# A change to a kernel

A Trainium2 kernel in Tile. Each change is traced through the code before it is run; then its result is given, and at the end why.

## The inputs

From the reference program:

~~~python
kernel_name = 'mk_xattn_ffn_d1_seqx_r4_6fd75a'
~~~

The reference program's inputs, by name, type and shape:

~~~text
x: float32 [1, 2048, 256]
ctx_1024: float32 [1, 1601, 256]
mask_BxS2_bk0: bool [1, 1601]
L0_xattn_ln_x_g: float32 [256]
L0_xattn_ln_x_b: float32 [256]
L0_xattn_ln_l_g: float32 [256]
L0_xattn_ln_l_b: float32 [256]
L0_xattn_q_gamma: float32 [64]
L0_xattn_k_gamma: float32 [64]
L0_xattn_W_q: float32 [256, 256]
L0_xattn_W_kv: float32 [256, 512]
L0_xattn_W_out: float32 [256, 256]
L0_xattn_b_out: float32 [256]
L0_ffn_w1: float32 [1024, 256]
L0_ffn_conv_w: float32 [1024, 1, 3]
L0_ffn_conv_b: float32 [1024]
L0_ffn_w2: float32 [256, 1024]
~~~

## The kernel

This version passes the check below.

~~~python
from contextlib import ExitStack
import concourse.bass as bass
import concourse.tile as tile
from concourse import mybir
from concourse.bass import ts
from concourse.masks import make_identity
from concourse._compat import with_exitstack
F32 = mybir.dt.float32
BF16 = mybir.dt.bfloat16
U8 = mybir.dt.uint8
AF = mybir.ActivationFunctionType
ALU = mybir.AluOpType
AX = mybir.AxisListType
PSUM = bass.MemoryType.PSUM
P = 128
FMAX = 3.4028234663852886e38
MAGIC = 12582912.0
LN_EPS = 1e-5
RMS_EPS = 1e-8
QUANT_EPS = 1e-5
@with_exitstack
def kernel_body(
    ctx: ExitStack,
    tc: tile.TileContext,
    x: bass.AP,
    latent_ctx: bass.AP,
    mask: bass.AP,
    ln_x_g: bass.AP,
    ln_x_b: bass.AP,
    ln_l_g: bass.AP,
    ln_l_b: bass.AP,
    q_gamma: bass.AP,
    k_gamma: bass.AP,
    w_q: bass.AP,
    w_kv: bass.AP,
    w_out: bass.AP,
    b_out: bass.AP,
    w1: bass.AP,
    conv_w: bass.AP,
    conv_b: bass.AP,
    w2: bass.AP,
    out: bass.AP,
):
    nc = tc.nc
    _, NL, D = x.shape
    NX = latent_ctx.shape[1]
    DH = q_gamma.shape[0]
    H = D // DH
    NPAIR = H * DH // P
    ND = D // P
    HID = w1.shape[0]
    NH = HID // P
    NQB = NL // P
    G = 256
    QPG = G // P
    NG = NL // G
    QW = 512
    NU = NL // QW
    NSUB = QW // P
    assert QW == 512 and NSUB * D == NPAIR * QW
    assert D == 256 and NPAIR == 2 and NL % 512 == 0
    x_t = x.rearrange("o (n p) d -> p (o n) d", p=P)
    out_t = out.rearrange("o (n p) d -> p (o n) d", p=P)
    NCB = (NX + P - 1) // P
    NLB = NL // P
    NKB = NCB + NLB
    NK = NKB * P
    const = ctx.enter_context(tc.tile_pool(name="const", bufs=1))
    sm = ctx.enter_context(tc.tile_pool(name="sm", bufs=4))
    ident = const.tile([P, P], F32, name="ident")
    make_identity(nc, ident)
    ident16 = const.tile([P, P], BF16, name="ident16")
    nc.vector.tensor_copy(ident16, ident)
    ones = const.tile([P, P], F32, name="ones")
    nc.gpsimd.memset(ones, 1.0)
    ones16 = const.tile([P, P], BF16, name="ones16")
    nc.vector.memset(ones16, 1.0)
    neg_half = const.tile([P, 2 * H], F32, name="neg_half")
    nc.gpsimd.memset(neg_half, -0.5)
    def inverse_root(x, floor, op, rows, shape, gpsimd=nc.gpsimd):
        gpsimd.tensor_scalar(x, x, floor, None, op)
        e = neg_half[:rows, : shape[-1]] if len(shape) == 1 else neg_half[
            :rows, : shape[0] * shape[1]
        ].rearrange("p (a b) -> p a b", a=shape[0])
        gpsimd.tensor_tensor(x, x, e, ALU.pow)
    wo_sb = const.tile([P, ND, D], F32, name="wo_sb")
    bo_sb = const.tile([P, D], F32, name="bo_sb")
    w1T = const.tile([P, ND, HID], BF16, name="w1T")
    w2T = const.tile([P, NH, D], BF16, name="w2T")
    cw_sb = const.tile([P, NH, 3], F32, name="cw_sb")
    cb_sb = const.tile([P, NH], F32, name="cb_sb")
    w_mean = const.tile([P, 2], F32, name="w_mean")
    maskc = const.tile([P, NCB], F32, name="maskc")
    xq_all = const.tile([P, ND, NL + 2], BF16, name="xq_all")
    units1 = const.tile([P, NQB], F32, name="units1")
    for edge in (0, NL + 1):
        nc.gpsimd.memset(xq_all[:, :, edge : edge + 1], 0.0)
    q_un = [const.tile([P, NPAIR * QW], F32, name=f"q_un{g}") for g in range(NU)]
    qT = [t.rearrange("p (j q) -> p j q", j=NPAIR) for t in q_un]
    x1 = [q_un[qb // NSUB].rearrange("p (s d) -> p s d", d=D)[:, qb % NSUB, :] for qb in range(NQB)]
    NC = QW // 32
    sel = const.tile([P, NC], F32, name="sel")
    nc.vector.tensor_copy(sel, ident[:, 0:NC])
    for base in (32, 80, 112):
        nc.vector.tensor_tensor(sel, sel, ident[:, base : base + NC], ALU.add)
    second = const.tile([P, 1], F32, name="second")
    nc.vector.memset(second, 0.0)
    for base in (32, 96):
        nc.vector.memset(second[base : base + 32, :], -1.0)
    att = ExitStack()
    keys = att.enter_context(tc.tile_pool(name="keys", bufs=1))
    kT = keys.tile([P, NPAIR, NK], F32, name="kT")
    v_sb = keys.tile([P, NKB, D], F32, name="v_sb")
    if NX % P:
        nc.gpsimd.memset(kT[:, :, NX : NCB * P], 0.0)
        nc.gpsimd.memset(v_sb[:, NCB - 1, :], 0.0)
    ring = att.enter_context(tc.tile_pool(name="ring", bufs=NCB + 1))
    mxp = att.enter_context(tc.tile_pool(name="mxp", bufs=1))
    ps_1 = ctx.enter_context(tc.tile_pool(name="ps_1", bufs=1, space=PSUM))
    ps_b = att.enter_context(tc.tile_pool(name="ps_b", bufs=3, space=PSUM))
    ps_o = att.enter_context(tc.tile_pool(name="ps_o", bufs=1, space=PSUM))
    def big(name):
        return ps_b.tile([P, 2, 512], F32, tag="big", name=name)
    def bank(name, shape, dtype=F32):
        return ps_1.tile(shape, dtype, tag="bank", name=name)
    def halves(hh):
        return slice(hh * DH, (hh + 1) * DH)
    class InOrder:
        def __init__(self, engine):
            self.engine = engine
        def __getattr__(self, name):
            def call(*args, **kwargs):
                return tc.keep_in_program_order(getattr(self.engine, name)(*args, **kwargs))
            return call
    tensor, vector = InOrder(nc.tensor), InOrder(nc.vector)
    scalar, gpsimd = InOrder(nc.scalar), InOrder(nc.gpsimd)
    units = [(g, pr) for g in range(NU) for pr in range(NPAIR)]
    mxs, staged = {}, {}
    def raw_scores(u, j, st, start=True, tensor=tensor):
        g, pr = units[u]
        for hh in range(2):
            tensor.matmul(
                st[:, hh, :], kT[halves(hh), pr, ts(j, P)], qT[g][halves(hh), pr, :],
                start=start, stop=True,
            )
    def look_ahead(u, j):
        free = u == 0
        if u not in mxs:
            mxs[u] = mxp.tile([P, 2, NC, NKB], F32, tag="mxs", name="mxs")
        st = big("sa")
        raw_scores(u, j, st, tensor=nc.tensor if free else tensor)
        yield
        if j < NCB:
            sg = ring.tile([P, 2, QW], F32, tag="sg", name="sg")
            (nc.scalar if free else scalar).activation(
                sg, st, AF.Identity, bias=maskc[:, j : j + 1]
            )
            staged[u, j] = st = sg
        yield
        (nc.vector if free else vector).tensor_reduce(
            mxs[u][:, :, :, j], st.rearrange("p h (c i) -> p h c i", i=32), AX.X, ALU.max,
            apply_transpose=True,
        )
        yield
    with tc.tile_pool(name="pro", bufs=1, side="right") as pro, tc.tile_pool(
        name="pw", bufs=2, side="right"
    ) as pw:
        groups = [(True, a, 4, P) for a in range(0, NL, 512)]
        for a in range(0, NX, 512):
            n = min(512, NX - a)
            groups.append((False, a, n // P, P) if n >= P else (False, a, 1, n))
        order = [0] + list(range(NL // 512, len(groups))) + list(range(1, NL // 512))
        groups = [groups[i] for i in order]
        toks = {}
        def load(i):
            latent, t0, nb, rows = groups[i]
            t = pw.tile([P, 4, D], F32, tag="tok", name="tok", bufs=3)
            if latent:
                nc.sync.dma_start(t, x_t[:, t0 // P : t0 // P + 4, :])
            else:
                nc.sync.dma_start(
                    t[:rows, :nb, :],
                    latent_ctx[0, t0 : t0 + nb * rows, :].rearrange("(b p) d -> p b d", p=rows),
                )
            toks[i] = t
        load(0)
        load(1)
        def column(name, src):
            t = pro.tile([P, ND], F32, name=name)
            nc.scalar.dma_start(t, src.rearrange("(c p) -> p c", p=P))
            return t
        def head_column(name, src):
            t = pro.tile([P, 1], F32, name=name)
            for i in range(P // DH):
                nc.scalar.dma_start(t[i * DH : (i + 1) * DH, :], src.rearrange("(d o) -> d o", o=1))
            return t
        lg, lb = column("lg", ln_l_g), column("lb", ln_l_b)
        wkv_sb = pro.tile([P, ND, 2 * D], F32, name="wkv_sb")
        nc.scalar.dma_start(wkv_sb, w_kv.rearrange("(c p) o -> p c o", p=P))
        wq_sb = pro.tile([P, ND, D], F32, name="wq_sb")
        nc.scalar.dma_start(wq_sb, w_q.rearrange("(c p) o -> p c o", p=P))
        kg, qg = head_column("kg", k_gamma), head_column("qg", q_gamma)
        xg, xb = column("xg", ln_x_g), column("xb", ln_x_b)
        mask8c = pro.tile([P, NCB], U8, name="mask8c")
        nc.gpsimd.memset(mask8c, 0)
        full = NX // P
        nc.scalar.dma_start(mask8c[:, :full], mask[0, : full * P].rearrange("(j p) -> p j", p=P))
        if NX % P:
            nc.scalar.dma_start(
                mask8c[: NX % P, full : full + 1], mask[0, full * P :].rearrange("(p o) -> p o", o=1)
            )
        nc.sync.dma_start(wo_sb, w_out.rearrange("(c p) o -> p c o", p=P))
        nc.sync.dma_start(bo_sb, b_out.rearrange("(o d) -> o d", o=1).to_broadcast([P, D]))
        nc.sync.dma_start(cw_sb, conv_w.rearrange("(c p) o k -> p c (o k)", p=P))
        nc.sync.dma_start(cb_sb, conv_b.rearrange("(c p) -> p c", p=P))
        def normalize(i):
            latent, _, nb, rows = groups[i]
            t = toks[i]
            st = pw.tile([P, 4, 6], F32, tag="st", name="st")
            mv = pw.tile([P, 4, 2], F32, tag="mv", name="mv")
            rs = pw.tile([P, 4], F32, tag="rs", name="rs")
            for b in range(nb):
                nc.vector.bn_stats(st[:rows, b, :], t[:rows, b, :])
                nc.vector.bn_aggr(mv[:rows, b, :], st[:rows, b, :])
            r, v = rs[:rows, :nb], mv[:rows, :nb, 1]
            if latent:
                nc.vector.tensor_scalar(r, v, 1.0 + LN_EPS, None, ALU.mult)
                inverse_root(r, LN_EPS * LN_EPS, ALU.add, rows, (nb,))
            else:
                nc.vector.tensor_copy(r, v)
                inverse_root(r, LN_EPS, ALU.add, rows, (nb,))
            for b in range(nb):
                nc.vector.tensor_scalar(
                    t[:rows, b, :], t[:rows, b, :], mv[:rows, b, 0:1], rs[:rows, b : b + 1],
                    ALU.subtract, ALU.mult,
                )
        feats = {}
        def to_features(i):
            latent, _, nb, rows = groups[i]
            g, b_ = (lg, lb) if latent else (xg, xb)
            n = nb * rows
            t = toks.pop(i)
            feats[i] = pw.tile([P, ND, 512], F32, tag="feat", name="feat")
            tp = big("tp")
            for c in range(ND):
                for b in range(nb):
                    nc.tensor.transpose(
                        tp[:, c, b * rows : (b + 1) * rows], t[:rows, b, ts(c, P)],
                        ident[:rows, :rows],
                    )
                nc.scalar.activation(
                    feats[i][:, c, :n], tp[:, c, :n], AF.Identity,
                    bias=b_[:, c : c + 1], scale=g[:, c : c + 1],
                )
        later = []
        def head_norm(src, nb, rows, gamma, dst, then):
            raw = pw.tile([P, 2, D], F32, tag="raw", name="raw", bufs=4)
            sq = pw.tile([P, 2, D], F32, tag="sq", name="sq")
            ss = pw.tile([P, 2, H], F32, tag="ss", name="ss", bufs=4)
            nc.scalar.activation(sq[:rows, :nb, :], src, AF.Square, scale=DH ** -0.5)
            nc.scalar.copy(raw[:rows, :nb, :], src)
            nc.vector.tensor_reduce(
                ss[:rows, :nb, :], sq[:rows, :nb, :].rearrange("p b (h d) -> p b h d", d=DH),
                AX.X, ALU.add,
            )
            s = ss[:rows, :nb, :]
            inverse_root(s, RMS_EPS * RMS_EPS, ALU.max, rows, (nb, H))
            def finish():
                nn = pw.tile([P, 2, D], F32, tag="nn", name="nn")
                nc.vector.tensor_tensor(
                    nn[:rows, :nb, :].rearrange("p b (h d) -> p b h d", d=DH),
                    raw[:rows, :nb, :].rearrange("p b (h d) -> p b h d", d=DH),
                    s.unsqueeze(3).to_broadcast([rows, nb, H, DH]), ALU.mult,
                )
                tp = ps_o.tile([P, NPAIR, 2 * P], F32, tag="ot", name="tph")
                for b in range(nb):
                    for j in range(NPAIR):
                        nc.tensor.transpose(
                            tp[:, j, b * rows : (b + 1) * rows], nn[:rows, b, ts(j, P)],
                            ident[:rows, :rows],
                        )
                nc.scalar.activation(dst, tp[:, :, : nb * rows], AF.Copy, scale=gamma)
                then()
            later.append(finish)
        ready = []
        def project_kv(j, nb, rows, feat, c0):
            kv = big("kv")
            for b in range(nb):
                for c in range(ND):
                    nc.tensor.matmul(
                        kv[:rows, b, :], feat[:, c, c0 + b * rows : c0 + (b + 1) * rows],
                        wkv_sb[:, c, :], start=(c == 0), stop=(c == ND - 1),
                    )
            nc.scalar.copy(v_sb[:rows, j : j + nb, :], kv[:rows, :nb, D:])
            head_norm(
                kv[:rows, :nb, :D], nb, rows, kg, kT[:, :, j * P : j * P + nb * rows],
                lambda: ready.extend(range(j, j + nb)),
            )
        def project_q(qb, feat, c0):
            qp = bank("qp", [P, 2, D])
            for b in range(2):
                for c in range(ND):
                    nc.tensor.matmul(
                        qp[:, b, :], feat[:, c, c0 + b * P : c0 + (b + 1) * P], wq_sb[:, c, :],
                        start=(c == 0), stop=(c == ND - 1),
                    )
            g, s = divmod(qb, NSUB)
            head_norm(qp, 2, P, qg, qT[g][:, :, s * P : (s + 2) * P], lambda: None)
        def parts(i):
            latent, t0, nb, rows = groups[i]
            feat = feats.pop(i)
            if latent:
                for b in range(0, nb, 2):
                    yield lambda b=b: project_q(t0 // P + b, feat, b * P)
            for b in range(0, nb, 2):
                n = min(2, nb - b)
                j = t0 // P + b + (NCB if latent else 0)
                yield lambda j=j, n=n, b=b: project_kv(j, n, rows, feat, b * P)
        normalize(0)
        nc.vector.tensor_scalar(qg, qg, DH ** -0.5, None, ALU.mult)
        to_features(0)
        normalize(1)
        nc.vector.tensor_scalar(maskc, mask8c, FMAX, -FMAX, ALU.mult, ALU.add)
        for i in range(len(groups)):
            if i + 2 < len(groups):
                load(i + 2)
            for n, part in enumerate(parts(i)):
                part()
                if n == 0 and i + 1 < len(groups):
                    to_features(i + 1)
                    if i + 2 < len(groups):
                        normalize(i + 2)
                if len(later) > 2:
                    later.pop(0)()
                for _ in range(min(2, len(ready))):
                    list(look_ahead(0, ready.pop(0)))
        while later or ready:
            if later:
                later.pop(0)()
            if ready:
                list(look_ahead(0, ready.pop(0)))
    plan = {}
    def at(k, call, first=False):
        calls = plan.setdefault(k, [])
        calls.insert(0 if first else len(calls), call)
    def quant_scales(amax, n, vector=nc.vector):
        vector.tensor_scalar(amax, amax, QUANT_EPS, None, ALU.max)
        sc = sm.tile([P, QPG], F32, tag="qsc", name="qsc")
        vector.reciprocal(sc[:, :n], amax)
        vector.tensor_scalar(sc[:, :n], sc[:, :n], 127.0, None, ALU.mult)
        return sc
    def product_units(amax, i):
        vector.tensor_scalar(amax, amax, w_mean[:, i : i + 1], 1.0 / 127.0, ALU.mult, ALU.mult)
    def as_rows(cols, n):
        cm = sm.tile([P, QPG, P], F32, tag="cm", name="cm", bufs=2)
        for i in range(n):
            gpsimd.tensor_scalar(cm[:, i, :], ones, cols[:, i : i + 1], None, ALU.mult)
        return cm
    def repeat_rows(tp, cm):
        for i in range(QPG):
            tensor.transpose(tp[:, i, :], cm[:, i, :], ident)
    wk = ctx.enter_context(tc.tile_pool(name="wk", bufs=1, side="right"))
    ptp = ctx.enter_context(tc.tile_pool(name="ptp", bufs=5, side="right"))
    acp = ctx.enter_context(tc.tile_pool(name="acp", bufs=2, side="right"))
    with att:
        shifts = {}
        def column_maxima(u):
            m1 = sm.tile([P, 2 * NC], F32, tag="m1", name="m1", bufs=2)
            vector.tensor_reduce(
                m1, mxs.pop(u).rearrange("p h c j -> p (h c) j"), AX.X, ALU.max
            )
            m4 = sm.tile([P, 4, 2 * NC], F32, tag="m4", name="m4", bufs=2)
            vector.tensor_copy(m4, m1.unsqueeze(1).to_broadcast([P, 4, 2 * NC]))
            return m4
        def transpose_maxima(m4):
            tp = big("tpm")[:, 0, :P]
            tensor.transpose(tp, m4.rearrange("p a b -> p (a b)"), ident)
            return tp
        def row_maxima(tp):
            nm = sm.tile([P, 32], F32, tag="nm", name="nm", bufs=2)
            vector.tensor_reduce(
                nm, tp.rearrange("p (a i) -> p i a", a=4), AX.X, ALU.max, negate=True
            )
            hi = sm.tile([P, 32], BF16, tag="hi", name="hi", bufs=2)
            scalar.copy(hi, nm)
            return nm, hi
        def place_maxima(nm, hi):
            val = sm.tile([P, 32], F32, tag="val", name="val", bufs=2)
            vector.scalar_tensor_tensor(val, hi, second, nm, ALU.mult, ALU.add)
            rows = wk.tile([P, NC, 32], BF16, tag="rows", name="rows", bufs=2)
            vector.tensor_tensor(
                rows, val.unsqueeze(1).to_broadcast([P, NC, 32]),
                sel.unsqueeze(2).to_broadcast([P, NC, 32]), ALU.mult,
            )
            return rows.rearrange("p c i -> p (c i)")
        def shift(st, rows, stop):
            for hh in range(2):
                tensor.matmul(
                    st[:, hh, :], ones16[halves(hh), :], rows[halves(hh), :], start=True, stop=stop
                )
        def spread_shift(u, rows):
            st = big("sh")
            shift(st, rows, True)
            nb = wk.tile([P, 2, QW], F32, tag="nb", name="nb")
            scalar.copy(nb, st)
            shifts[u] = (rows, nb)
        def subtract(u, j):
            gpsimd.tensor_tensor(staged[u, j], staged[u, j], shifts[u][1], ALU.add)
        def again(u, j):
            st = big("st")
            shift(st, shifts[u][0], False)
            raw_scores(u, j, st, start=False)
            staged[u, j] = st
        def exponential(u, j):
            pt = ptp.tile([P, 2, QW], F32, tag="pt", name="pt")
            scalar.activation(pt, staged.pop((u, j)), AF.Exp)
            return pt
        def attend(u, j, pt, ot, first, last):
            g, pr = units[u]
            for hh in range(2):
                h = 2 * pr + hh
                tensor.matmul(
                    ot[halves(hh), :], v_sb[:, j, h * DH : (h + 1) * DH], pt[:, hh, :],
                    start=first, stop=last,
                )
        def by_vector(u, b, n):
            if b == NB - 1:
                return n == 1
            return n == 1 and (b % 3 == 1 or (u == len(units) - 1 and b > 0))
        def add_up(u, b, n, pt, sums):
            acc = sums[n % 2]
            if by_vector(u, b, n):
                vector.tensor_tensor(acc, acc, pt, ALU.add)
            elif b == NB - 1:
                gpsimd.tensor_tensor(acc, acc, pt, ALU.add)
            elif b == 0:
                gpsimd.dma_start(acc, pt)
            else:
                gpsimd.dma_start(acc, pt, accum_op=ALU.add)
        def finish_unit(k, ot, sums, dst):
            vector.tensor_copy(dst, ot)
            box = {}
            acc, acd = sums
            def join():
                gpsimd.tensor_tensor(acc, acc, acd, ALU.add)
            def denominators():
                box["dn"] = bank("dn", [P, QW])
                for hh in range(2):
                    tensor.matmul(
                        box["dn"][halves(hh), :], ones[:, :DH], acc[:, hh, :],
                        start=True, stop=True,
                    )
            def divide():
                vector.reciprocal(box["dn"], box["dn"])
                vector.tensor_tensor(dst, dst, box["dn"], ALU.mult)
            for n, call in ((0, join), (1, denominators), (2, divide)):
                at(k + n, call)
        def finish_block(k, qb, oT, sub):
            box = {}
            def project_out():
                box["po"] = bank("po", [P, D])
                for c in range(ND):
                    tensor.matmul(
                        box["po"], oT[:, c, ts(sub, P)], wo_sb[:, c, :],
                        start=(c == 0), stop=(c == ND - 1),
                    )
            def residual():
                vector.tensor_tensor(x1[qb], box["po"], x1[qb], ALU.add)
                st = sm.tile([P, 6], F32, tag="st3", name="st3")
                box["mv"] = sm.tile([P, 2], F32, tag="mv3", name="mv3")
                vector.bn_stats(st, x1[qb])
                vector.bn_aggr(box["mv"], st)
            def inverse_deviation():
                inverse_root(box["mv"][:, 1:2], LN_EPS, ALU.add, P, (1,), gpsimd)
            def normalize():
                box["y"] = wk.tile([P, D], F32, tag="y", name="y")
                vector.tensor_scalar(
                    box["y"], x1[qb], box["mv"][:, 0:1], box["mv"][:, 1:2], ALU.subtract, ALU.mult
                )
                vector.tensor_reduce(
                    units1[:, qb : qb + 1], box["y"], AX.X, ALU.max, apply_absolute_value=True
                )
                box["sc"] = quant_scales(units1[:, qb : qb + 1], 1, vector)
            def quantize():
                vector.tensor_scalar(box["y"], box["y"], box["sc"][:, 0:1], None, ALU.mult)
                box["yq"] = wk.tile([P, D], BF16, tag="yq", name="yq", bufs=2)
                vector.tensor_scalar(box["yq"], box["y"], MAGIC, -MAGIC, ALU.add, ALU.add)
            def transpose():
                box["tp"] = bank("tpq", [P, ND, P], BF16)
                for c in range(ND):
                    tensor.transpose(box["tp"][:, c, :], box["yq"][:, ts(c, P)], ident16)
            def spread():
                t0 = 1 + qb * P
                scalar.copy(xq_all[:, :, t0 : t0 + P], box["tp"])
            def bias():
                gpsimd.tensor_tensor(x1[qb], x1[qb], bo_sb, ALU.add)
            for n, call in (
                (-1, bias), (0, project_out), (1, residual), (1, inverse_deviation), (2, normalize),
                (3, quantize), (3, transpose), (4, spread),
            ):
                at(k + n, call, call in (residual, spread))
        def quantize_weight(src, i):
            w_sb, box = [], {}
            def load():
                for k in range(2):
                    t = ring.tile([P, 2 * QW], F32, tag="sg", name="w_sb")
                    nc.sync.dma_start(t.rearrange("p (a d) -> p a d", d=src.shape[2]), src[:, k])
                    w_sb.append(t)
            def sums():
                box["part"] = sm.tile([P, 2], F32, tag="part", name="part")
                for k in range(2):
                    vector.tensor_reduce(
                        box["part"][:, k : k + 1], w_sb[k], AX.X, ALU.add,
                        apply_absolute_value=True,
                    )
            def total():
                box["tot"] = bank("tot", [P, 1])
                for k in range(2):
                    tensor.matmul(
                        box["tot"], ones, box["part"][:, k : k + 1], start=(k == 0), stop=(k == 1)
                    )
            def mean():
                wm = w_mean[:, i : i + 1]
                vector.tensor_scalar(
                    wm, box["tot"], 1.0 / (D * HID), QUANT_EPS, ALU.mult, ALU.max
                )
                box["wr"] = sm.tile([P, 1], F32, tag="wr", name="wr")
                vector.reciprocal(box["wr"], wm)
                box["wi"] = ring.tile([P, 4 * QW], BF16, tag="sg", name="wi")
            def part(k):
                f = w_sb[k]
                vector.tensor_scalar(f, f, box["wr"], MAGIC, ALU.mult, ALU.add)
                vector.tensor_scalar(f, f, MAGIC + 1.0, MAGIC - 1.0, ALU.min, ALU.max)
                vector.tensor_scalar(box["wi"][:, ts(k, 2 * QW)], f, -MAGIC, None, ALU.add)
            return box, load, [sums, total, mean, lambda: part(0), lambda: part(1)]
        def transpose_w1(box, c):
            wi = box["wi"].rearrange("p (a d) -> p a d", a=NH)
            tp = bank("tw1", [P, HID], BF16)
            for a in range(NH):
                tensor.transpose(tp[:, ts(a, P)], wi[:, a, ts(c, P)], ident16)
            scalar.copy(w1T[:, c, :], tp)
        def transpose_w2(box, hf):
            wi = box["wi"].rearrange("p (a d) -> p a d", a=ND)
            tp = bank("tw2", [P, NH // 2, D], BF16)
            for i in range(NH // 2):
                for a in range(ND):
                    tensor.transpose(
                        tp[:, i, ts(a, P)], wi[:, a, ts(hf * (NH // 2) + i, P)], ident16
                    )
            scalar.copy(w2T[:, ts(hf, NH // 2), :], tp)
        def weight_tasks(k):
            box1, load1, rest1 = quantize_weight(w1.rearrange("(k a p) d -> p k a d", p=P, k=2), 0)
            box2, load2, rest2 = quantize_weight(w2.rearrange("(k a p) d -> p k a d", p=P, k=2), 1)
            calls = [load1, load2, *rest1[:2], *rest2[:1], rest1[2], rest2[1], *rest1[3:], *rest2[2:]]
            calls += [lambda c=c: transpose_w1(box1, c) for c in range(ND)]
            calls += [lambda c=c: transpose_w2(box2, c) for c in range(2)]
            for n, call in enumerate(calls):
                at(k + n // 2, call)
        assert NKB == 29 and NCB == 13
        beats = [[NCB + i, i] for i in range(NCB)] + [list(range(2 * NCB, NKB))]
        NB = len(beats)
        AHEAD = NCB - 2
        early = [[0, 1, 2]] + [[i + 2] for i in range(1, AHEAD)]
        latents = iter(range(NCB, NKB))
        for i in range(1, AHEAD):
            early[i] += [next(latents) for _ in range(1 if i in (2, 5, 7, 10) else 2)]
        assert next(latents, None) is None
        pts = {}
        def unit_beat(k):
            u, b = divmod(k, NB)
            return (u, b, beats[b]) if u < len(units) else (u, b, [])
        def subtract_all(k):
            u, _, blocks = unit_beat(k)
            for j in blocks:
                if j < NCB:
                    subtract(u, j)
        spread_shift(0, place_maxima(*row_maxima(transpose_maxima(column_maxima(0)))))
        subtract_all(0)
        subtract_all(1)
        for j in beats[0]:
            if j >= NCB:
                again(0, j)
            pts[0, j] = exponential(0, j)
        oT = mx = ot = sums = None
        for k in range(len(units) * NB):
            u, b, blocks = unit_beat(k)
            v, _, following = unit_beat(k + 1)
            g, pr = units[u]
            ahead = u + 1 < len(units)
            if b == 0:
                if pr == 0:
                    oT = wk.tile([P, NPAIR, QW], F32, tag="oT", name="oT")
                ot = ps_o.tile([P, QW], F32, tag="ot", name="ot")
                sums = [acp.tile([P, 2, QW], F32, tag=t, name=t) for t in ("acc", "acd")]
                if not ahead:
                    weight_tasks(k + 4)
            pieces = plan.pop(k, [])
            for n, j in enumerate(blocks):
                if not by_vector(u, b, n):
                    add_up(u, b, n, pts[u, j], sums)
            if ahead and b == AHEAD:
                mx = column_maxima(u + 1)
            for j in following:
                if j < NCB:
                    pts[v, j] = exponential(v, j)
            looks = [look_ahead(u + 1, j) for j in early[b]] if ahead and b < AHEAD else []
            for n in range(max(1, len(looks))):
                for part in looks[n : n + 1]:
                    list(part)
                if n == 0:
                    for j in following:
                        if j >= NCB:
                            again(v, j)
                            pts[v, j] = exponential(v, j)
            if ahead and b == AHEAD + 1:
                spread_shift(u + 1, mx)
            for call in pieces:
                call()
            for n, j in enumerate(blocks):
                attend(u, j, pts[u, j], ot, (b, n) == (0, 0), (b, n) == (NB - 1, len(blocks) - 1))
            for n, j in enumerate(blocks):
                if by_vector(u, b, n):
                    add_up(u, b, n, pts[u, j], sums)
                del pts[u, j]
            if ahead and b == AHEAD:
                mx = place_maxima(*row_maxima(transpose_maxima(mx)))
            subtract_all(k + 2)
            if b == NB - 1:
                finish_unit(k + 1, ot, sums, oT[:, pr, :])
                if pr == NPAIR - 1:
                    nc.sync.dma_start(
                        q_un[g].rearrange("p (s d) -> p s d", d=D), x_t[:, ts(g, NSUB), :]
                    )
                    for sub in range(NSUB):
                        finish_block(k + 5 + 2 * sub, g * NSUB + sub, oT, sub)
    fp = ctx.enter_context(tc.tile_pool(name="fp", bufs=2))
    ps_h = ctx.enter_context(tc.tile_pool(name="ps_h", bufs=2, space=PSUM))
    ps_f = ctx.enter_context(tc.tile_pool(name="ps_f", bufs=2, space=PSUM))
    ps_y = ctx.enter_context(tc.tile_pool(name="ps_y", bufs=1, space=PSUM))
    ib_all = fp.tile([P, NL + 2], F32, name="ib_all", bufs=1)
    for edge in (0, NL + 1):
        nc.gpsimd.memset(ib_all[:, edge : edge + 1], 0.0)
    NP = NH // 2
    groups_ = [{} for _ in range(NG)]
    chunk = {}
    def small(name):
        return ps_f.tile([P, QPG, P], F32, tag="small", name=name)
    def unit_rows(g):
        cols = units1[:, g * QPG : (g + 1) * QPG]
        product_units(cols, 0)
        groups_[g]["cm"] = as_rows(cols, QPG)
    def unit_spread(g):
        tb = small("tpu")
        repeat_rows(tb, groups_[g].pop("cm"))
        scalar.copy(ib_all[:, 1 + g * G : 1 + (g + 1) * G], tb.rearrange("p i t -> p (i t)"))
    def hidden(s):
        g, c = s // NP, s % NP * 2
        ph = ps_h.tile([P, 2, 512], F32, tag="ph", name="ph")
        for j in range(2):
            for k in range(ND):
                tensor.matmul(
                    ph[:, j, : G + 2], w1T[:, k, ts(c + j, P)],
                    xq_all[:, k, g * G : g * G + G + 2], start=(k == 0), stop=(k == ND - 1),
                )
        chunk[s] = {"ph": ph}
    def dequantize(s):
        t0 = s // NP * G
        h = fp.tile([P, 2, G + 2], F32, tag="h", name="h", bufs=3)
        vector.tensor_tensor(
            h, chunk[s].pop("ph")[:, :, : G + 2],
            ib_all[:, t0 : t0 + G + 2].unsqueeze(1).to_broadcast([P, 2, G + 2]), ALU.mult,
        )
        chunk[s]["h"] = h
    def taps(s):
        g, c = s // NP, s % NP * 2
        if c == 0:
            groups_[g]["t"] = fp.tile([P, NH, G], F32, tag="t", name="t", bufs=3)
        t, h = groups_[g]["t"], chunk[s]["h"]
        side = fp.tile([P, 2, G], F32, tag="side", name="side", bufs=3)
        for j in range(2):
            scalar.activation(
                t[:, c + j, :], h[:, j, 1 : G + 1], AF.Identity,
                bias=cb_sb[:, c + j : c + j + 1], scale=cw_sb[:, c + j, 1:2],
            )
            scalar.activation(side[:, j, :], h[:, j, 0:G], AF.Copy, scale=cw_sb[:, c + j, 0:1])
        chunk[s]["side"] = side
    def last_tap(s):
        g, c = s // NP, s % NP * 2
        t, h, side = groups_[g]["t"], chunk[s]["h"], chunk[s]["side"]
        for j in range(2):
            vector.scalar_tensor_tensor(
                t[:, c + j, :], h[:, j, 2 : G + 2], cw_sb[:, c + j, 2:3], t[:, c + j, :],
                ALU.mult, ALU.add,
            )
        gpsimd.tensor_tensor(side, side, t[:, c : c + 2, :], ALU.add)
    def silu(s):
        g, c = s // NP, s % NP * 2
        scalar.activation(groups_[g]["t"][:, c : c + 2, :], chunk.pop(s)["side"], AF.Silu)
    def magnitudes(g):
        b = groups_[g]
        b["m"] = fp.tile([P, G], F32, tag="m", name="m")
        vector.tensor_reduce(
            b["m"], b["t"].rearrange("p c t -> p t c"), AX.X, ALU.max, apply_absolute_value=True
        )
    def columns(g):
        b = groups_[g]
        b["tp"] = small("tpa")
        for i in range(QPG):
            tensor.transpose(b["tp"][:, i, :], b["m"][:, ts(i, P)], ident)
    def scales(g):
        b = groups_[g]
        b["unit"] = sm.tile([P, QPG], F32, tag="am2", name="am2")
        vector.tensor_reduce(b["unit"], b.pop("tp"), AX.X, ALU.max)
        sc = quant_scales(b["unit"], QPG, vector)
        b["cm"] = as_rows(sc, QPG)
        product_units(b["unit"], 1)
    def scales_spread(g):
        b = groups_[g]
        b["tb"] = small("tpb")
        repeat_rows(b["tb"], b.pop("cm"))
    def rounding(g, c):
        b = groups_[g]
        half = b["t"][:, ts(c, NH // 2), :]
        vector.tensor_tensor(
            half, half,
            b["tb"].rearrange("p i t -> p (i t)").unsqueeze(1).to_broadcast([P, NH // 2, G]),
            ALU.mult,
        )
        if c == 0:
            b["hq"] = fp.tile([P, NH, G], BF16, tag="hq", name="hq")
        vector.tensor_scalar(
            b["hq"][:, ts(c, NH // 2), :], half, MAGIC, -MAGIC, ALU.add, ALU.add
        )
    def product(g):
        b = groups_[g]
        b["py"] = ps_y.tile([P, QPG, D], F32, tag="py", name="py")
        for i in range(QPG):
            for c in range(NH):
                tensor.matmul(
                    b["py"][:, i, :], b["hq"][:, c, ts(i, P)], w2T[:, c, :],
                    start=(c == 0), stop=(c == NH - 1),
                )
    def residual_out(g):
        b = groups_[g]
        for i in range(QPG):
            qb = g * QPG + i
            res = fp.tile([P, D], F32, tag="res", name="res", bufs=3)
            vector.scalar_tensor_tensor(
                res, b["py"][:, i, :], b["unit"][:, i : i + 1], x1[qb], ALU.mult, ALU.add
            )
            nc.sync.dma_start(out_t[:, qb, :], res)
    later_pieces = {
        6: (magnitudes,), 7: (columns, scales),
        8: (scales_spread, lambda g: rounding(g, 0)), 9: (lambda g: rounding(g, 1),),
        10: (product,), 11: (residual_out,),
    }
    last = NG * NP
    def slot(s):
        if s == 0:
            unit_spread(0)
            unit_spread(1)
            hidden(0)
        if 0 <= s - 2 < last:
            silu(s - 2)
        if s < last:
            dequantize(s)
            taps(s)
        if s % NP == 3 and s // NP + 2 < NG:
            unit_rows(s // NP + 2)
        if 0 <= s - 1 < last:
            last_tap(s - 1)
        for g in range(NG):
            for call in later_pieces.get(s - g * NP, ()):
                call(g)
            if g > 1 and s == (g - 2) * NP + 3:
                unit_spread(g)
        if s + 1 < last:
            hidden(s + 1)
    unit_rows(0)
    unit_rows(1)
    for s in range(last + NP + 4):
        for call in plan.pop(len(units) * NB + s, []):
            call()
        slot(s)
    assert not plan
_INS = [
    'x', 'ctx_1024', 'mask_BxS2_bk0',
    'L0_xattn_ln_x_g', 'L0_xattn_ln_x_b', 'L0_xattn_ln_l_g', 'L0_xattn_ln_l_b',
    'L0_xattn_q_gamma', 'L0_xattn_k_gamma', 'L0_xattn_W_q', 'L0_xattn_W_kv', 'L0_xattn_W_out',
    'L0_xattn_b_out', 'L0_ffn_w1', 'L0_ffn_conv_w', 'L0_ffn_conv_b', 'L0_ffn_w2',
]
_OUTS = [((1, 2048, 256), 'float32')]
def kernel(**inputs):
    import numpy as _np
    import concourse.bacc as _bacc
    import concourse.tile as _tile
    from concourse import mybir as _mybir
    from concourse.bass_utils import run_bass_kernel_spmd as _run
    nc = _bacc.Bacc("TRN2", target_bir_lowering=False, num_devices=1)
    arrays, args = {}, []
    for name in _INS:
        a = _np.ascontiguousarray(inputs[name])
        arrays[f"in_{name}_dram"] = a
        args.append(nc.dram_tensor(f"in_{name}_dram", a.shape, _mybir.dt.from_np(a.dtype), kind="ExternalInput").ap())
    for i, (shape, dtype) in enumerate(_OUTS):
        dt = _mybir.dt.from_np(_np.dtype(dtype))
        args.append(nc.dram_tensor(f"out_{i}_dram", shape, dt, kind="ExternalOutput").ap())
    with _tile.TileContext(nc) as tc:
        kernel_body(tc, *args)
    r = _run(nc, [arrays], core_ids=[0])
    got = tuple(r.results[0][f"out_{i}_dram"] for i in range(len(_OUTS)))
    return got[0]
~~~

## The check

Each version is built for the chip and then run in the instruction-level simulator with its race detector on. The run must end, and the outputs must be finite and agree with the reference within bounds. A version can fail by a data race, a semaphore race, a deadlock, NaN or inf, wrong values, a read of memory that it has not written, or a refusal by the build. The simulator fills memory that was never written with NaN and refuses most reads of bytes that still belong to an earlier tile. Tile gives a tile its slot at its first write; tiles of one tag take their slots in the order in which the code first writes them, while other ready work may be reordered; a deadlock over slots is found when the kernel is built. The race detector takes semaphore waits and drains, with what follows from them, as order. Queue order serves between TensorE's matmuls and transposes, except in the row-tile case below; on another engine it does not order a compute instruction's write after an earlier compute instruction's read, whatever the distance. It also counts as data races, when nothing orders them, two engines on one PSUM bank and 32-partition quadrant, reads included; two matmuls from different row tiles of one tiling mode into one bank and quadrant; and two Pool instructions in which different Q7 cores both read or both write the same 16 partitions, the cores being counted from each operand's start partition. A wait on an engine's compute instruction covers its earlier compute instructions. Most reads of SBUF or PSUM bytes last written under another tensor's name are refused, padding included.

## Change 1, to the kernel above

~~~diff
--- before.py
+++ after.py
@@ -340,9 +340,9 @@
             if ready:
                 list(look_ahead(0, ready.pop(0)))
     plan = {}
-    def at(k, call, first=False):
-        calls = plan.setdefault(k, [])
-        calls.insert(0 if first else len(calls), call)
+    MID, END = 0, 1
+    def at(k, call, when):
+        plan.setdefault((k, when), []).append(call)
     def quant_scales(amax, n, vector=nc.vector):
         vector.tensor_scalar(amax, amax, QUANT_EPS, None, ALU.max)
         sc = sm.tile([P, QPG], F32, tag="qsc", name="qsc")
@@ -373,19 +373,20 @@
             vector.tensor_copy(m4, m1.unsqueeze(1).to_broadcast([P, 4, 2 * NC]))
             return m4
         def transpose_maxima(m4):
-            tp = big("tpm")[:, 0, :P]
-            tensor.transpose(tp, m4.rearrange("p a b -> p (a b)"), ident)
+            tp = big("tpm")
+            tensor.transpose(tp[:, 0, :P], m4.rearrange("p a b -> p (a b)"), ident)
             return tp
         def row_maxima(tp):
             nm = sm.tile([P, 32], F32, tag="nm", name="nm", bufs=2)
-            vector.tensor_reduce(
-                nm, tp.rearrange("p (a i) -> p i a", a=4), AX.X, ALU.max, negate=True
-            )
             hi = sm.tile([P, 32], BF16, tag="hi", name="hi", bufs=2)
-            scalar.copy(hi, nm)
-            return nm, hi
-        def place_maxima(nm, hi):
-            val = sm.tile([P, 32], F32, tag="val", name="val", bufs=2)
+            for dst in (hi, nm):
+                vector.tensor_reduce(
+                    dst, tp[:, 0, :P].rearrange("p (a i) -> p i a", a=4), AX.X, ALU.max,
+                    negate=True,
+                )
+            return tp, nm, hi
+        def place_maxima(tp, nm, hi):
+            val = tp[:, 1, :32]
             vector.scalar_tensor_tensor(val, hi, second, nm, ALU.mult, ALU.add)
             rows = wk.tile([P, NC, 32], BF16, tag="rows", name="rows", bufs=2)
             vector.tensor_tensor(
@@ -404,8 +405,8 @@
             nb = wk.tile([P, 2, QW], F32, tag="nb", name="nb")
             scalar.copy(nb, st)
             shifts[u] = (rows, nb)
-        def subtract(u, j):
-            gpsimd.tensor_tensor(staged[u, j], staged[u, j], shifts[u][1], ALU.add)
+        def subtract(u, j, eng):
+            eng.tensor_tensor(staged[u, j], staged[u, j], shifts[u][1], ALU.add)
         def again(u, j):
             st = big("st")
             shift(st, shifts[u][0], False)
@@ -423,26 +424,31 @@
                     ot[halves(hh), :], v_sb[:, j, h * DH : (h + 1) * DH], pt[:, hh, :],
                     start=first, stop=last,
                 )
-        def by_vector(u, b, n):
-            if b == NB - 1:
-                return n == 1
-            return n == 1 and (b % 3 == 1 or (u == len(units) - 1 and b > 0))
-        def add_up(u, b, n, pt, sums):
-            acc = sums[n % 2]
-            if by_vector(u, b, n):
-                vector.tensor_tensor(acc, acc, pt, ALU.add)
+        def add_up(u, b, n, pt, sums, by_vector):
+            acc, acd, acv = sums
+            if by_vector != (n == 1 and (b % 3 == 0 or b == NB - 1 or u == len(units) - 1)):
+                return
+            if by_vector:
+                if b == 0:
+                    vector.tensor_copy(acv, pt)
+                else:
+                    vector.tensor_tensor(acv, acv, pt, ALU.add)
             elif b == NB - 1:
                 gpsimd.tensor_tensor(acc, acc, pt, ALU.add)
-            elif b == 0:
-                gpsimd.dma_start(acc, pt)
             else:
-                gpsimd.dma_start(acc, pt, accum_op=ALU.add)
-        def finish_unit(k, ot, sums, dst):
+                dst = acd if n else acc
+                if b == n:
+                    gpsimd.dma_start(dst, pt)
+                else:
+                    gpsimd.dma_start(dst, pt, accum_op=ALU.add)
+        def finish_unit(k, ot, sums, dst, only_two):
             vector.tensor_copy(dst, ot)
             box = {}
-            acc, acd = sums
+            acc, acd, acv = sums
             def join():
-                gpsimd.tensor_tensor(acc, acc, acd, ALU.add)
+                vector.tensor_tensor(acc, acc, acv, ALU.add)
+                if not only_two:
+                    vector.tensor_tensor(acc, acc, acd, ALU.add)
             def denominators():
                 box["dn"] = bank("dn", [P, QW])
                 for hh in range(2):
@@ -453,8 +459,9 @@
             def divide():
                 vector.reciprocal(box["dn"], box["dn"])
                 vector.tensor_tensor(dst, dst, box["dn"], ALU.mult)
-            for n, call in ((0, join), (1, denominators), (2, divide)):
-                at(k + n, call)
+            at(k, join, END)
+            at(k + 1, denominators, MID)
+            at(k + 1, divide, END)
         def finish_block(k, qb, oT, sub):
             box = {}
             def project_out():
@@ -495,16 +502,16 @@
             def bias():
                 gpsimd.tensor_tensor(x1[qb], x1[qb], bo_sb, ALU.add)
             for n, call in (
-                (-1, bias), (0, project_out), (1, residual), (1, inverse_deviation), (2, normalize),
-                (3, quantize), (3, transpose), (4, spread),
+                (-1, bias), (0, project_out), (0, residual), (1, inverse_deviation), (2, normalize),
+                (2, quantize), (3, transpose), (3, spread),
             ):
-                at(k + n, call, call in (residual, spread))
+                at(k + n, call, MID if call in (project_out, transpose) else END)
         def quantize_weight(src, i):
             w_sb, box = [], {}
             def load():
                 for k in range(2):
                     t = ring.tile([P, 2 * QW], F32, tag="sg", name="w_sb")
-                    nc.sync.dma_start(t.rearrange("p (a d) -> p a d", d=src.shape[2]), src[:, k])
+                    scalar.dma_start(t.rearrange("p (a d) -> p a d", d=src.shape[2]), src[:, k])
                     w_sb.append(t)
             def sums():
                 box["part"] = sm.tile([P, 2], F32, tag="part", name="part")
@@ -555,7 +562,7 @@
             calls += [lambda c=c: transpose_w1(box1, c) for c in range(ND)]
             calls += [lambda c=c: transpose_w2(box2, c) for c in range(2)]
             for n, call in enumerate(calls):
-                at(k + n // 2, call)
+                at(k + n // 2, call, END)
         assert NKB == 29 and NCB == 13
         beats = [[NCB + i, i] for i in range(NCB)] + [list(range(2 * NCB, NKB))]
         NB = len(beats)
@@ -569,14 +576,14 @@
         def unit_beat(k):
             u, b = divmod(k, NB)
             return (u, b, beats[b]) if u < len(units) else (u, b, [])
-        def subtract_all(k):
+        def subtract_all(k, eng):
             u, _, blocks = unit_beat(k)
             for j in blocks:
                 if j < NCB:
-                    subtract(u, j)
+                    subtract(u, j, eng)
         spread_shift(0, place_maxima(*row_maxima(transpose_maxima(column_maxima(0)))))
-        subtract_all(0)
-        subtract_all(1)
+        subtract_all(0, vector)
+        subtract_all(1, vector)
         for j in beats[0]:
             if j >= NCB:
                 again(0, j)
@@ -591,18 +598,15 @@
                 if pr == 0:
                     oT = wk.tile([P, NPAIR, QW], F32, tag="oT", name="oT")
                 ot = ps_o.tile([P, QW], F32, tag="ot", name="ot")
-                sums = [acp.tile([P, 2, QW], F32, tag=t, name=t) for t in ("acc", "acd")]
+                sums = [acp.tile([P, 2, QW], F32, tag="acc", name="acc", bufs=2), None, None]
                 if not ahead:
                     weight_tasks(k + 4)
-            pieces = plan.pop(k, [])
+            if b < NB - 2:
+                subtract_all(k + 2, gpsimd)
             for n, j in enumerate(blocks):
-                if not by_vector(u, b, n):
-                    add_up(u, b, n, pts[u, j], sums)
+                add_up(u, b, n, pts[u, j], sums, False)
             if ahead and b == AHEAD:
                 mx = column_maxima(u + 1)
-            for j in following:
-                if j < NCB:
-                    pts[v, j] = exponential(v, j)
             looks = [look_ahead(u + 1, j) for j in early[b]] if ahead and b < AHEAD else []
             for n in range(max(1, len(looks))):
                 for part in looks[n : n + 1]:
@@ -612,21 +616,30 @@
                         if j >= NCB:
                             again(v, j)
                             pts[v, j] = exponential(v, j)
+            for j in following:
+                if j < NCB:
+                    pts[v, j] = exponential(v, j)
             if ahead and b == AHEAD + 1:
                 spread_shift(u + 1, mx)
-            for call in pieces:
+            for call in plan.pop((k, MID), []):
                 call()
             for n, j in enumerate(blocks):
                 attend(u, j, pts[u, j], ot, (b, n) == (0, 0), (b, n) == (NB - 1, len(blocks) - 1))
+            for call in plan.pop((k, END), []):
+                call()
+            if b == 0:
+                sums[1:] = [
+                    acp.tile([P, 2, QW], F32, tag=t, name=t, bufs=1) for t in ("acd", "acv")
+                ]
             for n, j in enumerate(blocks):
-                if by_vector(u, b, n):
-                    add_up(u, b, n, pts[u, j], sums)
+                add_up(u, b, n, pts[u, j], sums, True)
                 del pts[u, j]
             if ahead and b == AHEAD:
                 mx = place_maxima(*row_maxima(transpose_maxima(mx)))
-            subtract_all(k + 2)
+            if b >= NB - 2:
+                subtract_all(k + 2, vector)
             if b == NB - 1:
-                finish_unit(k + 1, ot, sums, oT[:, pr, :])
+                finish_unit(k + 1, ot, sums, oT[:, pr, :], not ahead)
                 if pr == NPAIR - 1:
                     nc.sync.dma_start(
                         q_un[g].rearrange("p (s d) -> p s d", d=D), x_t[:, ts(g, NSUB), :]
@@ -672,36 +685,36 @@
         )
         chunk[s]["h"] = h
     def taps(s):
-        g, c = s // NP, s % NP * 2
-        if c == 0:
-            groups_[g]["t"] = fp.tile([P, NH, G], F32, tag="t", name="t", bufs=3)
-        t, h = groups_[g]["t"], chunk[s]["h"]
-        side = fp.tile([P, 2, G], F32, tag="side", name="side", bufs=3)
+        c = s % NP * 2
+        h = chunk[s]["h"]
+        pre = fp.tile([P, 2, G], F32, tag="pre", name="pre", bufs=3)
+        side = fp.tile([P, 3, G], F32, tag="side", name="side", bufs=2)
         for j in range(2):
             scalar.activation(
-                t[:, c + j, :], h[:, j, 1 : G + 1], AF.Identity,
+                pre[:, j, :], h[:, j, 1 : G + 1], AF.Identity,
                 bias=cb_sb[:, c + j : c + j + 1], scale=cw_sb[:, c + j, 1:2],
             )
             scalar.activation(side[:, j, :], h[:, j, 0:G], AF.Copy, scale=cw_sb[:, c + j, 0:1])
-        chunk[s]["side"] = side
+        scalar.activation(side[:, 2, :], h[:, 1, 2 : G + 2], AF.Copy, scale=cw_sb[:, c + 1, 2:3])
+        chunk[s].update(pre=pre, side=side)
     def last_tap(s):
-        g, c = s // NP, s % NP * 2
-        t, h, side = groups_[g]["t"], chunk[s]["h"], chunk[s]["side"]
-        for j in range(2):
-            vector.scalar_tensor_tensor(
-                t[:, c + j, :], h[:, j, 2 : G + 2], cw_sb[:, c + j, 2:3], t[:, c + j, :],
-                ALU.mult, ALU.add,
-            )
-        gpsimd.tensor_tensor(side, side, t[:, c : c + 2, :], ALU.add)
+        c = s % NP * 2
+        h, pre, side = chunk[s]["h"], chunk[s]["pre"], chunk[s]["side"]
+        gpsimd.tensor_tensor(side[:, 1, :], side[:, 1, :], side[:, 2, :], ALU.add)
+        vector.scalar_tensor_tensor(
+            pre[:, 0, :], h[:, 0, 2 : G + 2], cw_sb[:, c, 2:3], pre[:, 0, :], ALU.mult, ALU.add
+        )
+        gpsimd.tensor_tensor(pre, pre, side[:, 0:2, :], ALU.add)
     def silu(s):
         g, c = s // NP, s % NP * 2
-        scalar.activation(groups_[g]["t"][:, c : c + 2, :], chunk.pop(s)["side"], AF.Silu)
+        if c == 0:
+            groups_[g]["t"] = fp.tile([P, G, NH], F32, tag="t", name="t", bufs=3)
+        t = groups_[g]["t"][:, :, c : c + 2]
+        scalar.activation(t.rearrange("p t c -> p c t"), chunk.pop(s)["pre"], AF.Silu)
     def magnitudes(g):
         b = groups_[g]
         b["m"] = fp.tile([P, G], F32, tag="m", name="m")
-        vector.tensor_reduce(
-            b["m"], b["t"].rearrange("p c t -> p t c"), AX.X, ALU.max, apply_absolute_value=True
-        )
+        vector.tensor_reduce(b["m"], b["t"], AX.X, ALU.max, apply_absolute_value=True)
     def columns(g):
         b = groups_[g]
         b["tp"] = small("tpa")
@@ -718,26 +731,22 @@
         b = groups_[g]
         b["tb"] = small("tpb")
         repeat_rows(b["tb"], b.pop("cm"))
-    def rounding(g, c):
+    def rounding(g, i):
         b = groups_[g]
-        half = b["t"][:, ts(c, NH // 2), :]
+        part = b["t"][:, ts(i, P), :]
         vector.tensor_tensor(
-            half, half,
-            b["tb"].rearrange("p i t -> p (i t)").unsqueeze(1).to_broadcast([P, NH // 2, G]),
-            ALU.mult,
+            part, part, b["tb"][:, i, :].unsqueeze(2).to_broadcast([P, P, NH]), ALU.mult
         )
-        if c == 0:
-            b["hq"] = fp.tile([P, NH, G], BF16, tag="hq", name="hq")
-        vector.tensor_scalar(
-            b["hq"][:, ts(c, NH // 2), :], half, MAGIC, -MAGIC, ALU.add, ALU.add
-        )
+        if i == 0:
+            b["hq"] = fp.tile([P, G, NH], BF16, tag="hq", name="hq")
+        vector.tensor_scalar(b["hq"][:, ts(i, P), :], part, MAGIC, -MAGIC, ALU.add, ALU.add)
     def product(g):
         b = groups_[g]
         b["py"] = ps_y.tile([P, QPG, D], F32, tag="py", name="py")
         for i in range(QPG):
             for c in range(NH):
                 tensor.matmul(
-                    b["py"][:, i, :], b["hq"][:, c, ts(i, P)], w2T[:, c, :],
+                    b["py"][:, i, :], b["hq"][:, ts(i, P), c], w2T[:, c, :],
                     start=(c == 0), stop=(c == NH - 1),
                 )
     def residual_out(g):
@@ -779,9 +788,11 @@
     unit_rows(0)
     unit_rows(1)
     for s in range(last + NP + 4):
-        for call in plan.pop(len(units) * NB + s, []):
+        for call in plan.pop((len(units) * NB + s, MID), []):
             call()
         slot(s)
+        for call in plan.pop((len(units) * NB + s, END), []):
+            call()
     assert not plan
 _INS = [
     'x', 'ctx_1024', 'mask_BxS2_bk0',
~~~

### Trace

1. Hunks, in order.
 - `at`/`plan`: keys become `(k, when)`, with MID and END.
 - `transpose_maxima`, `row_maxima`, `place_maxima`: the whole "big" tile (two PSUM banks) is kept, `hi` comes from a VectorE reduce, `val` sits in `tp[:, 1, :32]`.
 - `subtract`: the engine becomes a parameter.
 - `add_up`, `finish_unit`: three sums; `acc` has bufs 2, `acd` and `acv` bufs 1.
 - `finish_block`, `quantize_weight.load`, `weight_tasks`: new beats or a new place within the beat, and the load moves to the scalar queue.
 - Main loop: `subtract_all(k + 2, gpsimd)` moves to the beat's start, and `exponential(v, j)` for `j < NCB` moves from before the looks to after them. Tags "sg" and "pt".
 - FFN: `pre`, a three-row `side`, `t` and `hq` stored `[P, G, NH]`.
 - Tail: MID before `slot`, END after it.

2. Maxima. `tp[:, 1, :32]` is fp32, written by `vector.scalar_tensor_tensor` and read by the next `vector.tensor_tensor`. A 4-byte VectorE write to PSUM is legal by the Trainium skill's PSUM page. The inputs `hi` and `nm` are in SBUF, and the second instruction has one PSUM input (`val`) beside `sel`. TensorE wrote bank 0 of the tile, and these VectorE instructions follow its transpose by data dependency. `hi` is bf16 from a max, and nothing is summed; it rounds the same fp32 maximum that `scalar.copy` rounded. Whether the builder dislikes a bf16 output of a max is not on the printed lines; it is no accumulation. Each column's `val` is still hi, or nm minus hi on the rows where `second` is -1. Closed.

3. Sums, first trips. At b=0, n=0 goes to `gpsimd.dma_start(acc, pt)` since b == n. n=1 has b % 3 == 0, so the False pass returns before `acd`, still None, could be used. After END, `sums[1:]` is filled, and the True pass does `tensor_copy(acv, pt)`. At b=1, n=1 for a non-last unit, `dst = acd` and b == n, so a plain copy initialises it. b=2 accumulates; b=3, n=1 goes to acv. At b=13 the blocks are 26, 27, 28: n=0 and n=2 add on gpsimd into acc, n=1 on vector into acv. In the last unit every n=1 goes to acv, acd is never written, and `only_two` skips its read. Every block is added once.

4. Do the single slots of `acv` and `acd` lock? `finish_unit(k + 1, ...)` puts `join` at END of the next unit's b=0. END runs before the new `acp.tile` calls and before `tensor_copy(acv, pt)`. The old reads therefore precede the new writes on vector, and the new `acd` is written at b=1. `acc` has two slots; `denominators` reads the old one at b=1. Closed by `plan.pop((k, END), [])` standing above `sums[1:] =`. Bytes of the pool: 2+1+1 tiles of 4 KiB, as the former 4.

5. "bank" slot. `dn` is taken at MID of b=1 and last read by `divide` at END of it. `po` is read by `residual` at END of its beat, `tpq` by `spread` likewise. In the last unit `total` and `mean` are one beat apart, at b=5 and b=6, and 7 and 8; the earlier block pieces end at the last beat of the unit before. No overlapping "bank" use appears.

6. Subtraction order. For b < 12, `subtract_all(k + 2, gpsimd)` touches the same unit, whose shift is known. At b=12 and 13 it touches the next unit, after `spread_shift(u + 1, mx)` at b = AHEAD+1 = 12. `exponential` of block b+1 needs the subtraction made at beat b-1. Before the loop `subtract_all(0)` and `(1)` cover beats 0 and 1. The values are right.

7. Ring slots with the moved exponentials. The pool is `ring ... bufs=NCB + 1`, so 14 slots of tag "sg". The prologue stages u=0's blocks 0..12: 13 tiles. Before the loop, `exponential(0, 0)` reads block 0 and frees its slot. Entering k=0, the live tiles are blocks 1..12, 12 tiles, with 2 slots free.
 Before the change, beat 0 issued `exponential(v, 1)` first: 11 live, 3 free; then `early[0] = [0, 1, 2]` staged three: 14 of 14. The old order used the ring exactly full.

8. Is the same count safe now? Beat 0, u=0, with `looks` for u+1=1:
 - `look_ahead(1, 0)`: `scalar.activation(sg, ...)`, 13 live.
 - then `again(0, 14)` and its exponential, which read PSUM and free no ring slot.
 - `look_ahead(1, 1)`: 14 live.
 - `look_ahead(1, 2)`: a 15th tile is needed.
 The next freed slot would be that of `staged[0, 1]`. Its last reader is `exponential(0, 1)`, now in the loop below the looks.

9. Could that exponential run ahead anyway? `look_ahead` with u=1 has `free` False, so its activation goes through `scalar`, the `InOrder` wrapper calling `tc.keep_in_program_order`. `exponential` uses the same wrapper. Both are ScalarE instructions and the staging write precedes in the code, so the exponential stays behind it. The write waits for a slot whose release waits for an instruction behind the write. Could another tile free a slot? Blocks 2..12 of unit 0 are popped by later exponentials still, and unit 1's blocks 0 and 1 are needed in the next unit. `subtract` reads and writes in place and releases nothing. The ring's other users, `w_sb` and `wi`, come in the last unit. No schedule gives the 15th tile a slot: the cycle is certain.

10. Correction check of the constants: AHEAD = 11, and `early` for i=1..10 holds block i+2, so 3+10 = 13 staged per unit; neither `early` nor `bufs=NCB + 1` is in the diff. At b=1 the old order had 14 live, `exponential` of block 2 made 13, and one look made 14. The new order would be one over there too. The shortfall is one slot at the first beat with looks, and it is not a miscount of unit 0 alone.

11. "pt" tag, 5 slots: b=12 holds 2 and adds 3; b=13 holds 3 and adds 2. This fits.

12. FFN. `side[:, 2, :]` holds the third tap of channel chunk c+1, added to `side[:, 1, :]` by gpsimd, while vector adds that tap of chunk c into `pre[:, 0, :]`. `gpsimd.tensor_tensor(pre, pre, side[:, 0:2, :])` joins all taps. `t` as `[P, G, NH]` is written through a rearranged view whose dim 0 remains the partition; `rounding` halves over tokens and `product` reads `[:, ts(i, P), c]`, a strided stationary operand of 128 columns, legal. `rounding(g, 1)` runs on the second 128 tokens with `tb[:, 1, :]`. All elements of hq are written before `product`. `pre` adds 6 KiB while side stays at 6 KiB; the FFN total cannot be formed without HID.

13. Weighing. The sums, maxima and FFN close. The certain fault, on every schedule, is the third look at k=0: the "sg" staging write waits for `exponential(0, 1)`, queued behind it on ScalarE. It would be met while the kernel is built, before any simulated value exists. The bf16 output of the max is only a faint doubt about a refusal. The forecast is a slot deadlock found at build.

Verdict before the run: it deadlocks (chance of passing: 4 in 100).

### Result

The version deadlocked.

~~~text
DeadlockException: Deadlock detected!
Tile sg_1101 (needed by I-1102, InstActivation from kernel.py::133) is waiting for a slot of tag 'sg' (without tag= or offset=, a tile's tag is its name) of pool 'ring' (bufs=14); all of that tag's slots are held by sg_1082, sg_1095, sg_456, sg_484, sg_490, sg_544, sg_550, sg_578, sg_584, sg_642, sg_648, sg_707, sg_713, sg_738.
Tile sa_1129 (needed by I-1130, InstMatmult from kernel.py::133) is waiting for a slot of tag 'big' of pool 'ps_b' (bufs=3); all of that tag's slots are held by sa_1098, sa_1116, st_1122.
If the tiles on a line above must be live at the same time, raise bufs= for their tag or give some of them another tag.
  line 819, in kernel: with _tile.TileContext(nc) as tc:
~~~

## Trying a fix

Steps 8 and 9 found this: sg_1101 is the fifteenth live tile for the 14 slots of `ring`. The `big` line (sa_1129) is likely a consequence. A release must precede the looks; another slot costs 4 KiB per partition, so the early exponential is restored.

~~~diff
--- before.py
+++ after.py
@@ -608,4 +608,7 @@
             if ahead and b == AHEAD:
                 mx = column_maxima(u + 1)
+            for j in following:
+                if j < NCB:
+                    pts[v, j] = exponential(v, j)
             looks = [look_ahead(u + 1, j) for j in early[b]] if ahead and b < AHEAD else []
             for n in range(max(1, len(looks))):
@@ -617,7 +620,4 @@
                             again(v, j)
                             pts[v, j] = exponential(v, j)
-            for j in following:
-                if j < NCB:
-                    pts[v, j] = exponential(v, j)
             if ahead and b == AHEAD + 1:
                 spread_shift(u + 1, mx)
~~~

Beat 0 enters with 12 live tiles, drops to 11, and three looks make 14; each later beat frees one before staging one. The subtraction that each exponential needs was issued a beat earlier, and `pt` still peaks at 5. No memory is added. The risk is a second fault behind the deadlock, in the one-slot sums, the PSUM `val`, or the rearranged FFN. Those counts close in the code, so passing is likely. Chance of passing: 86 in 100.

The patched version passed the check.

The run confirms that the build ends and the outputs agree, though the patched version was not run on a chip. It does not prove either hunk alone. The patch cures the fault and restores the earlier place of the exponentials, giving up only that move. "A release must precede the looks" is too strong: at beat 0 it need only precede the third staging look, and looks at latent blocks stage nothing. Reordering `early` alone would not mend it: with each release after the looks, at most 12 of the 13 tiles can be staged by beat 10, and `column_maxima` needs all 13 at beat 11. "each later beat frees one before staging one" is false at beat 12, which neither frees nor stages, and at beats 11 and 13, which free one and stage none; the peak stays at 14.

## Why change 1 failed

A write that waits for a slot must not stand, on an engine kept in program order, ahead of the reader that frees the slot. The rule comes from the check's text on slots and from the wrapper's `tc.keep_in_program_order`. Before the change, the `j < NCB` exponential stood above every look of its beat, so each staging write came after a release. That order kept the exactly full ring safe.

On a chip. The build stops while the instructions are being ordered, so no program exists and nothing reaches a chip.

The trace in hindsight. The forecast was right, and steps 7 to 9 decided it. Step 2 is false in "Each column's `val` is still hi": where `second` is 0, `val` is `nm`, and the bf16 write to `rows` does the rounding. Step 12 is false in "cannot be formed without HID": `wi` has 4 * 512 = 2048 elements viewed as `a=NH` rows of D = 256, so NH is 8 and HID is 1024. Step 2's doubt about a bf16 output of the max is settled for this check, because the patched version keeps those lines and passes.

To carry over. When a reader that frees a slot is moved past writers of the same tag, and both are held in program order on one engine, recount the live tiles at each write against `bufs`. Include which writer comes first in each beat.
